# A change to a kernel

A Trainium2 kernel in raw Bass. Each change is traced through the code before it is run; then its result is given, and at the end why.

## The inputs

The reference program's inputs, by name, type and shape:

~~~text
x: float32 [4, 256, 256]
ctx_1024: float32 [4, 256, 128]
g_xattn: float32 [2]
g_ffn: float32 [2]
L0_xattn_Wq: float32 [128, 128]
L0_xattn_bq: float32 [128]
L0_xattn_Wk: float32 [128, 128]
L0_xattn_bk: float32 [128]
L0_ffn_gate_w: float32 [1408, 256]
L0_ffn_down_w: float32 [256, 704]
L0_ffn_gate_norm_w: float32 [256]
L0_ffn_down_norm_w: float32 [704]
L1_xattn_Wq: float32 [256, 2048]
L1_xattn_Wk: float32 [128, 2048]
L1_xattn_Wv: float32 [128, 2048]
L1_xattn_Wo: float32 [2048, 256]
L1_xattn_gq: float32 [128]
L1_xattn_gk: float32 [128]
L1_ffn_gate_w: float32 [64, 256]
L1_ffn_gu_w: float32 [64, 128, 256]
L1_ffn_dp_w: float32 [64, 256, 64]
L1_ffn_sh_gate_w: float32 [64, 256]
L1_ffn_sh_up_w: float32 [64, 256]
L1_ffn_sh_down_w: float32 [256, 64]
L1_ffn_sh_gate1_w: float32 [1, 256]
~~~

## The kernel

This version passes the check below. Parts that the changes do not touch are left out, as marked.

~~~python
from contextlib import ExitStack
import concourse.bass as bass
from concourse import mybir
F32 = mybir.dt.float32
F32R = mybir.dt.float32r
BF16 = mybir.dt.bfloat16
ALU = mybir.AluOpType
ACT = mybir.ActivationFunctionType
AX = mybir.AxisListType
P = 128
BATCH, SEQ, HID, CDIM = 4, 256, 256, 128
TOK = BATCH * SEQ
TILES = TOK // P
KH = HID // P
# ... lines 15 to 22 left out
EPAIRS = EXPERTS // 2
# ... lines 24 to 32 left out
def flamingo_kernel(nc, x_tok, ctx_tok, ctxT, qk0, bias0, gains, gate_wT, down_wT, down_tail,
                    norm_g1, norm_g2, gqk, head_qk, head_vo, router_w, expert_w, shared_w,
                    shared_down, outT, w_rows):
    with ExitStack() as ctx:
# ... lines 37 to 40 left out
        pairs = [ctx.enter_context(nc.psum_tensor(f"bank{2 * i}", [P, 2, 512], F32)) for i in range(4)]
        bank = [pairs[i // 2][:, i % 2, :] for i in range(8)]
# ... lines 43 to 56 left out
        tg = sb("tg", [P, 4])
# ... lines 58 to 112 left out
        l_hvo, l_out = [sem("l_hvo0"), sem("l_hvo1")], sem("l_out")
# ... lines 114 to 160 left out
        PIECES = (slice(0, SEQ), slice(SEQ, 2 * SEQ), slice(2 * SEQ, 4 * SEQ))
# ... lines 162 to 208 left out
        inter_hi, inter_lo = sd("inter_hi", [P, 2, 512], F32R), sd("inter_lo", [P, 2, 512], F32R)
        s_hi, s_lo = sd("s_hi", [P, KH, 2, EI], F32R), sd("s_lo", [P, KH, 2, EI], F32R)
        sdn_hi, sdn_lo = sd("sdn_hi", [P, HID], F32R), sd("sdn_lo", [P, HID], F32R)
        xT_end = sd("xT_end", [P, KH, TOK])
        final = sd("final", [P, 2, 2, 512])
# ... lines 214 to 222 left out
        t_G, t_U, t_SU, t_W, t_D, t_F, a_silu, a_Ihi, a_Ehi, v_mul1, v_mul2, v_Ilo, v_Elo, v_out = (sem(n) for n in (
            "t_G", "t_U", "t_SU", "t_W", "t_D", "t_F", "a_silu", "a_Ihi", "a_Ehi", "v_mul1", "v_mul2", "v_Ilo", "v_Elo",
            "v_out"))
        GB, UB = 6, 7
        ACC = [[0, 4], [1, 5]]
# ... lines 228 to 232 left out
        def bank4(i):
            return bank[i][:, :].rearrange("p (a n) -> p a n", a=2)
# ... lines 235 to 240 left out
        e_hi, e_lo = front_hi, front_lo
# ... lines 242 to 244 left out
        def split_mm(pe, out, l_hi, l_lo, r_hi_, r_lo_, start, stop):
            pe.matmul(out, l_hi, r_hi_, start=start, stop=False, skip_group_check=True)
            pe.matmul(out, l_hi, r_lo_, start=False, stop=False, skip_group_check=True)
            return pe.matmul(out, l_lo, r_hi_, start=False, stop=stop, skip_group_check=True)
        @block.sync
        def _(sp):
# ... lines 251 to 277 left out
            load_qk(2)
            sp.wait_ge(v_Wlo, 2)
            load_qk(3)
            load_vo(3)
            load_vo(4)
            sp.wait_ge(v_Wlo, 3)
            load_qk(4)
            load_vo(5)
            load_vo(6)
            load_vo(7)
            sp.wait_ge(v_Wlo, 4)
            load_qk(5)
            sp.wait_ge(v_Wlo, 5)
            load_qk(6)
            sp.wait_ge(g_Wlo, 1)
            load_qk(PAIRS - 1)
            for q in range(2):
                sp.wait_ge(g_Wlo, 4 + 3 * q)
                sp.dma_start(e_raw(q), expert_w[q]).then_inc(l_exp[q], 16)
            sp.wait_ge(t_M, PAIRS)
            sp.dma_start(e_raw(2), expert_w[2]).then_inc(l_exp[2], 16)
            def spread_rows(r, e, t):
                for h in range(2):
                    row = w_rows[bass.ds(e * 2 + h, 1), t * 512:(t + 1) * 512].rearrange("a n -> (a n)")
                    sp.dma_start(w_all[h * EI:(h + 1) * EI, r, :],
                                 row.partition_broadcast(EI)).then_inc(l_wall[r], 16)
            def keep_rows(half):
                sp.wait_ge(a_wk, half + 1)
                sp.dma_start(w_rows[:, half * 512:(half + 1) * 512], w_keep[0:EXPERTS, half, :]).then_inc(l_wrows, 16)
                sp.wait_ge(l_wrows, half * 16 + 16)
            def load_expert(r, e):
                sp.dma_start(e_raw(r),
                             expert_w[bass.ds(e, 1)].rearrange("a p n -> (a p) n")).then_inc(l_exp[r], 16)
            keep_rows(0)
            sp.wait_ge(t_K, GROUPS)
            for q in range(2):
                spread_rows(q, q, 0)
            sp.wait_ge(t_Y, 2 * (GROUPS - PAIRS + 4))
            load_expert(3, 3)
            for q in range(2, 4):
                spread_rows(q, q, 0)
            def first_half(q, r):
                sp.wait_ge(v_Elo, q - 5)
                load_expert(r, q)
                sp.wait_ge(v_mul2, q - 3)
                spread_rows(r, q, 0)
            for q in range(4, 6):
                sp.wait_ge(g_Elo, q - 3)
                load_expert(q - 4, q)
                sp.wait_ge(v_mul2, q - 3)
                spread_rows(q - 4, q, 0)
            for q in range(6, 24):
                first_half(q, q % 4)
            keep_rows(1)
            def move_x(a, b):
                to = xT_end[32 * (b % 4):32 * (b % 4) + 32, b // 4, :].rearrange("p (t n) -> p t n", t=TILES)
                sp.dma_start(to[:, :, 32 * a:32 * a + 32],
                             x_blocks[32 * a:32 * a + 32, :, 32 * b:32 * b + 32]).then_inc(l_xT, 16)
            for q in range(24, EPAIRS):
                first_half(q, q % 4)
                if q >= EPAIRS - 4:
                    sp.wait_ge(v_xT, 4)
                    move_x(q % 4, 0)
            def second_half(e, r):
                sp.wait_ge(v_Elo, e + (EPAIRS - 5))
                load_expert(r, e)
                sp.wait_ge(v_mul2, e + (EPAIRS - 3 if isinstance(e, int) and e < 4 else EPAIRS - 1))
                spread_rows(r, e, 1)
            for e in range(16):
                second_half(e, e % 4)
                if e < 12:
                    move_x(2 * e % 4, 1 + e // 2)
                    move_x(2 * e % 4 + 1, 1 + e // 2)
                else:
                    move_x(e % 4, 7)
            with sp.Fori(4, EPAIRS // 4 - 1) as i:
                for r in range(4):
                    second_half(i * 4 + r, r)
            for hb in range(2):
                sp.wait_ge(v_out, hb + 1)
# ... lines 358 to 367 stand in the diff
            pool.memset(ident[:, :], 0.0).then_inc(pool_const, 1)
            pool.memset(minus_half[:, :], -0.5).then_inc(pool_const, 1)
            pool.memset(minus_magic[:, :], -MAGIC).then_inc(pool_const, 1)
            pool.wait_ge(pool_const, 4)
            pool.affine_select(out=ident[:, :], in_=ident[:, :], compare_op=ALU.not_equal, fill=1.0, base=0,
                               pattern=[[-1, P]], channel_multiplier=1).then_inc(pool_const, 1)
            def power(asked, k, src, dst, n, done):
                pool.wait_ge(asked, k + 1)
                pool.tensor_tensor(dst, src, minus_half[:, 0:n], ALU.pow).then_inc(done, 1)
            def both_w(p):
                pool.wait_ge(l_hqk[p % 2], (p // 2) * 16 + 16)
                link_g(pool, pool.tensor_scalar(w_hi(p), raw[:, p % 2, :], 1.0, 0.0, ALU.mult, ALU.add))
                pool.tensor_tensor(w_lo(p), raw[:, p % 2, :], f(w_hi(p)), ALU.subtract).then_inc(g_Wlo, 1)
            def low_w(p, piece):
                c = slice(piece * 2 * P, (piece + 1) * 2 * P)
                pool.wait_ge(a_Whi, p)
                pool.tensor_tensor(w_lo(p)[:, c], raw[:, p % 2, c], f(w_hi(p)[:, c]),
                                   ALU.subtract).then_inc(g_Wlo, 1)
            def root_0(b):
                c = slice(2 * b, 2 * b + 2)
                pool.wait_ge(v_pw1, b + 1)
                pool.tensor_scalar(negm[:, c], mv[:, c, 0], -1.0, 0.0, ALU.mult, ALU.add)
                pool.tensor_scalar(vare[:, c], mv[:, c, 1], 1.0, EPS, ALU.mult, ALU.add).then_inc(g_va0, 1)
            def power_0(b):
                c = slice(2 * b, 2 * b + 2)
                pool.wait_ge(g_va0, b + 1)
                pool.tensor_tensor(rstd[:, c], vare[:, c], minus_half[:, 0:2], ALU.pow).then_inc(g_pw1, 1)
            def root_1(b):
                c = slice(2 * b, 2 * b + 2)
                pool.wait_ge(v_pw2, b + 1)
                pool.tensor_scalar(tinyB[:, 0, c], mv[:, c, 1], 1.0 + EPS, EPS * EPS, ALU.mult,
                                   ALU.add).then_inc(g_pw2, 1)
            def power_1(b):
                c = slice(2 * b, 2 * b + 2)
                pool.wait_ge(g_pw2, 2 * b + 1)
                pool.tensor_tensor(tinyB[:, 1, c], tinyB[:, 0, c], minus_half[:, 0:2], ALU.pow).then_inc(g_pw2, 1)
            def root_2(b):
                c = slice(2 * b, 2 * b + 2)
                pool.wait_ge(a_h1, 2 * b + 2)
                pool.tensor_scalar(tinyB[:, 5, c], sumh[:, c], 1.0 / INTER, EPS, ALU.mult, ALU.add).then_inc(g_pw3, 1)
            def power_2(b):
                c = slice(2 * b, 2 * b + 2)
                pool.wait_ge(g_pw3, 2 * b + 1)
                pool.tensor_tensor(tinyB[:, 6, c], tinyB[:, 5, c], minus_half[:, 0:2], ALU.pow).then_inc(g_pw3, 1)
            def root_3(b):
                c = slice(2 * b, 2 * b + 2)
                pool.wait_ge(v_pw1, b + BATCH + 1)
                pool.tensor_scalar(negm[:, c], mv[:, c, 0], -1.0, 0.0, ALU.mult, ALU.add)
                pool.tensor_scalar(vare[:, c], mv[:, c, 1], 1.0, EPS, ALU.mult, ALU.add).then_inc(g_va0, 1)
            def power_3(b):
                c = slice(2 * b, 2 * b + 2)
                pool.wait_ge(g_va0, b + BATCH + 1)
                pool.tensor_tensor(rstd[:, c], vare[:, c], minus_half[:, 0:2], ALU.pow).then_inc(g_pw1, 1)
            def scale_gain(gain, loaded):
                pool.wait_ge(loaded, 16)
                pool.tensor_scalar(gain[:, :], gain[:, :], GAIN, 0.0, ALU.mult, ALU.add).then_inc(g_gain, 1)
            def scale_back_1(b):
                c = slice(2 * b, 2 * b + 2)
                pool.wait_ge(v_sc1, b + 1)
                if b == 0:
                    pool.wait_ge(v_abs, 1)
                    pool.tensor_scalar(wsk[:, 0:1], wsc[:, 0:1], 1.0 / (127.0 * GAIN), 0.0, ALU.mult, ALU.add)
                pool.tensor_tensor(tinyB[:, 8, c], tinyB[:, 3, c], tinyB[:, 1, c], ALU.mult).then_inc(g_sc1, 1)
            def limit_1(b):
                c = slice(2 * b, 2 * b + 2)
                pool.wait_ge(g_sc1, 2 * b + 1)
                pool.tensor_scalar(tinyB[:, 4, c], tinyB[:, 8, c], 127.0, wsk[:, 0:1], ALU.max,
                                   ALU.mult).then_inc(g_sc1, 1)
            def scale_back_2(b):
                c = slice(2 * b, 2 * b + 2)
                pool.wait_ge(v_sc2, 2 * b + 2)
                if b == 0:
                    pool.wait_ge(v_abs, 3)
                    pool.wait_ge(a_tg, 1)
                    pool.tensor_scalar(wsk[:, 1:2], wsc[:, 1:2], 1.0 / (127.0 * GAIN), tg[:, 2:3], ALU.mult, ALU.mult)
                pool.tensor_tensor(tinyB[:, 9, c], amax2[:, c], tinyB[:, 6, c], ALU.mult).then_inc(g_sc2, 1)
            def limit_2(b):
                c = slice(2 * b, 2 * b + 2)
                pool.wait_ge(g_sc2, 2 * b + 1)
                pool.tensor_scalar(tinyB[:, 7, c], tinyB[:, 9, c], 127.0, wsk[:, 1:2], ALU.max,
                                   ALU.mult).then_inc(g_sc2, 1)
            def normalise_0(i):
                pool.wait_ge(g_pw1, i // 2 + 1)
                pool.tensor_scalar(u[:, i, :], x[:, i, :], negm[:, i:i + 1], rstd[:, i:i + 1], ALU.add,
                                   ALU.mult).then_inc(g_u0, 1)
            def normalise_1(i):
                pool.wait_ge(g_pw1, i // 2 + BATCH + 1)
                pool.tensor_scalar(u[:, i, :], x[:, i, :], negm[:, i:i + 1], rstd[:, i:i + 1], ALU.add,
                                   ALU.mult).then_inc(g_u1, 1)
            def round_gate(k):
                pool.wait_ge(v_abs, 2)
                pool.tensor_scalar(gate_raw[:, k, :], gate_raw[:, k, :], wsi[:, 0:1], MAGIC, ALU.mult,
                                   ALU.add).then_inc(g_gr, 1)
# ... lines 461 to 619 left out
            def shared_gate(half):
                pool.wait_ge(a_wexp, 2 * half + 2)
                wait(pool, t_wk, half)
                link_g(pool, pool.tensor_scalar(shg[:, :], shg[:, :], 0.5, 0.5, ALU.mult, ALU.add))
                link_g(pool, pool.tensor_scalar(shcat[:, :, 0].bitcast(F32R), shg[:, :], 1.0, 0.0, ALU.mult, ALU.add))
                pool.tensor_tensor(shcat[:, :, 1].bitcast(F32R), shg[:, :], shcat[:, :, 0],
                                   ALU.subtract).then_inc(g_sg, 1)
            for g in range(AHEAD, GROUPS):
# ... lines 628 to 658 left out
                if g in (27, 29):
                    pool.wait_ge(a_Ehi, q + 1)
                    pool.tensor_tensor(e_lo[:, q, :], e_raw(q), f(e_hi[:, q, :]),
# ... lines 662 to 674 left out
        def _(pe):
# ... lines 676 to 694 left out
            def query_key(i, h, bk):
                c = PIECES[h]
                pe.matmul(bank[bk][:, 0:c.stop - c.start], wqk0[:, i, :], ctxT_raw[:, c],
                          start=True, stop=True).then_inc(t_qkA, 1)
            def warm():
                pe.wait_ge(pool_const, 1)
                for _ in range(9):
                    pe.matmul(bank[4][:, 0:P], ones[:, :], ones[:, :], start=True, stop=True)
# ... lines 703 to 728 left out
            def sum_abs(parts, bk):
                pe.wait_ge(a_abs, parts[-1] + 1)
                for c in parts:
                    mm = pe.matmul(bank[bk][:, 0:1], ones[:, :], absum[:, c:c + 1], start=c == parts[0],
                                   stop=c == parts[-1], skip_group_check=True)
                mm.then_inc(t_abs, 1)
            def turn_q1(i, bk):
                pe.wait_ge(v_r1, i + 1)
                for k in range(KH):
                    mm = pe.transpose(bank[bk][:, k * P:(k + 1) * P], w1[:, i, k * P:(k + 1) * P], ident[:, :])
                mm.then_inc(t_q1, 1)
            def half_up(i, c0, done):
                for c in (c0, c0 + 1):
                    for k in range(KH):
                        mm = pe.matmul(bank[c][:, 0:HALF], qT[:, i % 2, k, :],
# ... lines 744 to 754 left out
            def turn_q2(i, bk):
                pe.wait_ge(v_r2, i + 1)
                for k in range(KI):
                    n = P if k < 5 else TAIL
                    to, c = bk + k // 4, k % 4
                    mm = pe.transpose(bank[to][0:n, c * P:(c + 1) * P], w2[:, i, k * P:k * P + n], ident[:, :])
                mm.then_inc(t_q2, 1)
            def down(i, bk2):
                pe.wait_ge(a_q2, i + 1)
                for k in range(KI):
                    n = P if k < 5 else TAIL
                    mm = pe.matmul(bank[bk2][:, HID:2 * HID], hT[0:n, i % 2, k, :], down_t[0:n, k, :],
                                   start=k == 0, stop=k == KI - 1)
                mm.then_inc(t_y2, 1)
            def project(out, lhs_hi, lhs_lo, c, p, w0, k, last):
                return split_mm(pe, out, lhs_hi[:, c:c + P], lhs_lo[:, c:c + P], w_hi(p)[:, w0:w0 + 256],
# ... lines 771 to 809 left out
            def scores(n):
                pe.wait_ge(v_Qlo, n + 1)
                pe.wait_ge(v_Klo, n + 1)
                for h in range(2):
                    wait(pe, a_exp, n * 4 - 2 + 2 * h)
                    for t in range(2):
                        c = slice(t * P, (t + 1) * P)
                        mm = split_mm(pe, bank4(SBK[h])[:, t, :], qh[:, h, n % 2, c], ql[:, h, n % 2, c],
# ... lines 818 to 832 left out
            def values(g):
# ... lines 834 to 838 left out
                for j in range(2):
                    mm = split_mm(pe, bank4(OBK), ctx_hi[:, 2 * b + j, :], ctx_lo[:, 2 * b + j, :],
                                  attT_hi[:, :, j, :], attT_lo[:, :, j, :], j == 0, j == 1)
                mm.then_inc(t_O, 1)
            def output(g, h):
# ... lines 844 to 849 left out
                for t in range(2):
                    c = slice(t * P, (t + 1) * P)
                    mm = split_mm(pe, bank4(YBK)[:, t, :], o_hi[:, h, c], o_lo[:, h, c],
# ... lines 853 to 855 left out
            def keep_busy(bk, times):
                for _ in range(times):
                    pe.matmul(bank[bk][:, :], ctxT_hi[:, 0:P], ctxT_hi[:, 0:512], start=True, stop=True)
# ... lines 859 to 877 left out
            def turn_weights(half, bk):
                pe.wait_ge(g_sg, 2 + half)
                wait(pe, v_wt, 3 * half)
                for i in range(4):
                    mm = pe.transpose(bank[bk][0:EXPERTS + 2, i * P:(i + 1) * P], chosen_all[:, i, :], ident[:, :])
# ... lines 883 to 889 left out
            def gate_mm(par, t, bk, part, done):
                for k in range(KH):
                    c = part * 256 + k * P
                    mm = split_mm(pe, bank[bk][:, :], e_hi[:, par, c:c + P], e_lo[:, par, c:c + P],
# ... lines 894 to 896 left out
            def experts_down(par, slot, t, s, start=False):
                pe.wait_ge(v_Ilo, s + 1)
                for hb in range(2):
                    c = 512 + hb * P
                    mm = split_mm(pe, bank[ACC[hb][t]][:, :], e_hi[:, par, c:c + P], e_lo[:, par, c:c + P],
                                  inter_hi[:, slot, :], inter_lo[:, slot, :], start, False)
# ... lines 903 to 1164 left out
                if g == 30:
                    pe.wait_ge(v_Klo, GROUPS)
                    gate_mm(0, 0, UB, 1, t_U)
            pe.wait_ge(g_Elo, 2)
            gate(1, 0, 1)
            output(GROUPS - 1, 0)
            output(GROUPS - 1, 1)
            up(1, 0, 1)
            pe.wait_ge(a_exp, 4 * GROUPS)
            experts_down(0, 0, 0, 0, True)
            def step(par, slot, t, s, q):
                pe.wait_ge(v_Elo, q - 1)
                gate(par, t, s)
                up(par, t, s)
            for q in range(2, 24):
                step(q % 4, q % 2, 0, q, q)
                experts_down((q - 1) % 4, (q - 1) % 2, 0, q - 1)
                if q in (8, 11):
                    pe.wait_ge(v_Tlo, 2 * GROUPS)
                    turn_rows_2(2 + q // 11, TBK[q // 11])
                if q == 12:
                    router(1, 0, 2)
                    router(1, 1, 3)
                if q == 20:
                    turn_weights(1, 3)
            with pe.Fori(6, EPAIRS // 4) as i:
                for r in range(4):
                    step(r, r % 2, 0, i * 4 + r, i * 4 + r)
                    experts_down((r - 1) % 4, (r - 1) % 2, 0, i * 4 + r - 1)
            def shared_up(t, bk):
                for k in range(KH):
                    mm = split_mm(pe, bank[bk][:, :], s_hi[:, k, :, :], s_lo[:, k, :, :],
                                  xnT_hi[:, k, t * 512:(t + 1) * 512], xnT_lo[:, k, t * 512:(t + 1) * 512],
                                  k == 0, k == KH - 1)
                mm.then_inc(t_SU, 1)
            def shared_gain(t):
                pe.matmul(bank[2 + t][:, :], ones_r[EXPERTS:EXPERTS + 2, :],
                          shT[EXPERTS:EXPERTS + 2, t * 512:(t + 1) * 512], start=True,
                          stop=True).then_inc(t_W, 1)
            def shared_down_mm(slot, t, s, start):
                pe.wait_ge(v_Ilo, s + 1)
                for hb in range(2):
                    c = slice(hb * P, (hb + 1) * P)
                    pe.matmul(bank[ACC[hb][t]][:, :], sdn_hi[:, c], inter_hi[:, slot, :], start=start, stop=False,
                              skip_group_check=True)
                    mm = pe.matmul(bank[ACC[hb][t]][:, :], sdn_lo[:, c], inter_hi[:, slot, :], start=False,
                                   stop=t == 0, skip_group_check=True)
                    mm.then_inc(t_F, 1)
            pe.wait_ge(a_wk, 3)
            shared_gain(0)
            shared_gain(1)
            pe.wait_ge(g_rw, 6)
            pe.wait_ge(a_silu, EPAIRS)
            shared_up(0, GB)
            pe.wait_ge(v_mul1, EPAIRS)
            shared_up(1, UB)
            experts_down(3, 1, 0, EPAIRS - 1)
            for e in range(4):
                q, s = EPAIRS + e, EPAIRS + 2 + e
                if e == 0:
                    pe.wait_ge(v_mul1, EPAIRS + 1)
                step(e, e % 2, 1, s, q)
                if e == 0:
                    shared_down_mm(0, 0, EPAIRS, False)
                    pe.wait_ge(v_mul2, EPAIRS + 2)
                    shared_down_mm(1, 1, EPAIRS + 1, True)
                else:
                    experts_down(e - 1, (e - 1) % 2, 1, s - 1)
            with pe.Fori(1, EPAIRS // 4 - 1) as i:
                for r in range(4):
                    s = i * 4 + (EPAIRS + 2 + r)
                    step(r, r % 2, 1, s, i * 4 + (EPAIRS + r))
                    experts_down((r - 1) % 4, (r - 1) % 2, 1, s - 1)
            for r in range(3):
                q = 2 * EPAIRS - 4 + r
                step(r, r % 2, 1, q + 2, q)
                experts_down((r - 1) % 4, (r - 1) % 2, 1, q + 1)
            def last_up(cols, bk, part, done):
                for k in range(KH):
                    c = part * 256 + k * P
                    mm = split_mm(pe, bank[bk][:, 0:256], e_hi[:, 3, c:c + P], e_lo[:, 3, c:c + P],
                                  xnT_hi[:, k, cols], xnT_lo[:, k, cols], k == 0, k == KH - 1)
                mm.then_inc(done, 1)
            def last_down(hb):
                c = 512 + hb * P
                for half in range(2):
                    cols = slice(half * 256, (half + 1) * 256)
                    pe.wait_ge(v_Ilo, 2 * EPAIRS + 2 + half)
                    mm = split_mm(pe, bank[ACC[hb][1]][:, cols], e_hi[:, 3, c:c + P], e_lo[:, 3, c:c + P],
                                  inter_hi[:, 1, cols], inter_lo[:, 1, cols], False, half == 1)
                mm.then_inc(t_F, 1)
            pe.wait_ge(v_Elo, 2 * EPAIRS - 2)
            pe.wait_ge(a_silu, 2 * EPAIRS + 1)
            last_up(slice(512, 768), GB, 0, t_G)
            pe.wait_ge(v_mul1, 2 * EPAIRS + 1)
            last_up(slice(512, 768), UB, 1, t_U)
            last_up(slice(768, 1024), 2, 0, t_G)
            last_up(slice(768, 1024), 3, 1, t_U)
            experts_down(2, 0, 1, 2 * EPAIRS)
            last_down(0)
            last_down(1)
        @block.scalar
        def _(act):
            def copy_rows(k, j, bk):
                act.wait_ge(t_u, k + 1)
                act.activation(xnT_hi[:, :, j * 256:(j + 1) * 256], bank4(bk), ACT.Copy).then_inc(a_u, 1)
            def copy_rows_0(b, bk):
                act.wait_ge(t_u0, b + 1)
                act.activation(xT[:, :, b * 256:(b + 1) * 256], bank4(bk), ACT.Copy).then_inc(a_x0, 1)
            def copy_qk(i, h, k, bk):
                act.wait_ge(t_qkA, k + 1)
                if k == 0:
                    act.wait_ge(l_small, 32)
                c = PIECES[h]
                act.activation(qkA[:, i, c], bank[bk][:, 0:c.stop - c.start], ACT.Identity,
                               bias=bqk[:, i:i + 1]).then_inc(a_qkA, 1)
            def exp_A(b, bk):
                act.wait_ge(v_mA, b + 1)
                for m in range(2):
                    act.activation(attA[:, b, m, :], bank4(bk)[:, m, :], ACT.Exp, bias=nmA[:, b, m:m + 1],
                                   accum_out=sumA[:, b, m:m + 1]).then_inc(a_eA, 1)
            def copy_att(b, bk):
                act.wait_ge(t_aA, b + 1)
                wait(act, t_oA, b - 1)
                act.activation(attT_A[:, b % 2, :, :], bank4(bk), ACT.Copy).then_inc(a_aA, 1)
            def split_w(p):
                act.wait_ge(l_hqk[p % 2], (p // 2) * 16 + 16)
                act.activation(w_hi(p), raw[:, p % 2, :], ACT.Copy).then_inc(a_Whi, 1)
            def square_k(n, bk):
                act.wait_ge(a_rawK, n + 1)
                for c in range(4):
                    sq = bank[bk][:, c * D:(c + 1) * D]
                    act.activation(sq, sq, ACT.Square,
                                   accum_out=ssq[:, n % 2, 4 + c:5 + c]).then_inc(a_sqK, 1)
            def copy_q1(i, bk):
                act.wait_ge(t_q1, i + 1)
                wait(act, t_z1, i - 1)
                act.activation(qT[:, i % 2, :, :].rearrange("p k n -> p (k n)"), bank[bk][:, 0:HID], ACT.Identity,
                               bias=minus_magic[:, 0:1]).then_inc(a_q1, 1)
            def turn_gate(k):
                act.wait_ge(g_gr, k + 1)
                act.activation(gate_t[:, k, :], gate_raw[:, k, :], ACT.Sign, bias=minus_magic[:, 0:1]).then_inc(a_gw, 1)
            def silu_0(i):
                act.wait_ge(t_y1, i + 1)
                if i == 0:
                    act.wait_ge(a_abs, 3)
                act.wait_ge(g_sc1, i // 2 * 2 + 2)
                wait(act, v_h1, i - 1)
                act.activation(silu_g[:, i % 2, :].rearrange("p (c n) -> p c n", c=2), pairs[0][:, :, 0:HALF],
                               ACT.Silu, scale=tinyB[:, 4, i:i + 1]).then_inc(a_s1, 1)
            def square_h(i):
                act.wait_ge(v_h1, i + 1)
                wait(act, a_h1, i)
                act.activation(junk[:, :], h_raw[:, i % 2, :], ACT.Square, accum_out=sumh[:, i:i + 1]).then_inc(a_h1, 1)
            def copy_q2(i, bk):
                act.wait_ge(t_q2, i + 1)
                wait(act, t_y2, i - 1)
                act.activation(hT[:, i % 2, :, :].rearrange("p k n -> p (k n)"),
                               pairs[bk // 2][:, :, :].rearrange("p a n -> p (a n)")[:, 0:KI * P],
                               ACT.Identity, bias=minus_magic[:, 0:1]).then_inc(a_q2, 1)
            def raw_q(n, bk=QBK):
                act.wait_ge(t_Q, n + 1)
                wait(act, t_TQ, n - 1)
                act.activation(q_raw[:, n % 2, :, :, :].rearrange("p t h d -> p (t h d)"), bank[bk][:, :],
                               ACT.Copy).then_inc(a_rawQ, 1)
            def square_q(n, bk=QBK):
                act.wait_ge(a_rawQ, n + 1)
                wait(act, v_mq, n - 1)
                for c in range(4):
                    sq = bank[bk][:, c * D:(c + 1) * D]
                    act.activation(sq, sq, ACT.Square,
                                   accum_out=ssq[:, n % 2, c:c + 1]).then_inc(a_sqQ, 1)
            def raw_k(n, bk=KBK):
                act.wait_ge(t_K, n + 1)
                wait(act, t_TK, n - 1)
                act.activation(k_raw[:, n % 2, :, :, :].rearrange("p t h d -> p (t h d)"), bank[bk][:, :],
# ... lines 1341 to 1371 left out
            def high_m(p, bk=KBK):
# ... lines 1373 to 1377 left out
                act.activation(m_hi[:, p, :, :], bank4(bk), ACT.Copy, scale=tg[:, 1:2]).then_inc(a_Mhi, 1)
            def whole_m(p, bk):
                act.wait_ge(t_M, p + 1)
                act.activation(m_raw[:, p, :, :], bank4(bk), ACT.Copy, scale=tg[:, 1:2]).then_inc(a_Mhi, 1)
# ... lines 1382 to 1385 left out
            def keep_rows(half, bk):
                act.wait_ge(t_wk, half + 1)
                act.activation(w_keep[0:EXPERTS + 2, half, :], bank[bk][0:EXPERTS + 2, :], ACT.Copy).then_inc(a_wk, 1)
# ... lines 1389 to 1392 left out
            def split_e(q):
                act.wait_ge(l_exp[q % 4], (q // 4) * 16 + 16)
                act.activation(e_hi[:, q % 4, :], e_raw(q % 4), ACT.Copy).then_inc(a_Ehi, 1)
            def silu(slot, s, q):
                act.wait_ge(t_G, q + 1)
                wait(act, v_mul1, s - 1)
                act.activation(gate_s[:, slot, :], bank[GB][:, :], ACT.Silu).then_inc(a_silu, 1)
            def high_inter(slot, s):
                act.wait_ge(v_mul2, s + 1)
                act.activation(inter_hi[:, slot, :], inter[:, slot, :], ACT.Copy).then_inc(a_Ihi, 1)
            def silu_shared(slot, s, t, bk):
                act.wait_ge(t_SU, t + 1)
                act.wait_ge(v_mul1, s - 1)
                act.activation(gate_s[EI:P, slot, :], bank[bk][0:EI, :], ACT.Silu).then_inc(a_silu, 1)
            def high_shared(slot, s):
                act.wait_ge(v_mul2, s + 1)
                act.activation(inter_hi[EI:P, slot, :], inter[EI:P, slot, :], ACT.Copy).then_inc(a_Ihi, 1)
# ... lines 1410 to 1412 left out
            def gates():
                act.wait_ge(l_small, 32)
                act.activation(tg[:, :], gains_raw[:, :], ACT.Tanh).then_inc(a_tg, 1)
# ... lines 1416 to 1433 left out
            def load_table(function):
                act.activation(spare[:, :], tg[:, 0:1], function)
# ... lines 1436 to 1647 left out
            def step(r, slot, s, q, expert_turn):
# ... lines 1649 to 1652 left out
                act.activation(e_hi[:, (r + 2) % 4, :], e_raw((r + 2) % 4), ACT.Copy).then_inc(a_Ehi, 1)
# ... lines 1654 to 1657 left out
            for q in range(2, 24):
                if q == 17:
                    silu(1, q, q)
                    weight_exps(1)
                    act.activation(spare[:, :], tg[:, 0:1], ACT.Silu)
# ... lines 1663 to 1682 left out
            for e in range(4):
                q, s = EPAIRS + e, EPAIRS + 2 + e
                silu(e % 2, s, q)
                if e < 2:
                    act.wait_ge(t_F, 2 * e + 2)
# ... lines 1688 to 1701 left out
            def last_silu(half, bk, s):
                cols = slice(half * 256, (half + 1) * 256)
                act.wait_ge(t_G, 2 * EPAIRS + half)
                act.wait_ge(v_mul1, 2 * EPAIRS)
                act.activation(gate_s[:, 1, cols], bank[bk][:, 0:256], ACT.Silu).then_inc(a_silu, 1)
            def last_high(half, s):
                cols = slice(half * 256, (half + 1) * 256)
                act.wait_ge(v_mul2, s + 1)
                act.activation(inter_hi[:, 1, cols], inter[:, 1, cols], ACT.Copy).then_inc(a_Ihi, 1)
# ... lines 1711 to 1716 left out
        def _(dve):
# ... lines 1718 to 1733 left out
            def ask_rstd(i0, i1, asked):
                dve.tensor_scalar(vare[:, i0:i1], mv[:, i0:i1, 1], EPS, None, ALU.add).then_inc(asked, 1)
# ... lines 1736 to 1739 left out
            def low_rows(k, j, bk):
                dve.wait_ge(a_u, k + 1)
                c = slice(j * 256, (j + 1) * 256)
# ... lines 1743 to 1762 left out
            def add_A(b, bk):
# ... lines 1764 to 1767 left out
                dve.scalar_tensor_tensor(xb, bank4(bk), tg[:, 0:1], xb, ALU.mult, ALU.add).then_inc(v_xA, 1)
# ... lines 1769 to 1780 left out
            def absmax_1(b):
                c = slice(2 * b, 2 * b + 2)
                dve.wait_ge(v_tg, 2 * b + 2)
                dve.tensor_reduce(T[:, 3, c], w1[:, c, :], AX.X, ALU.max, apply_absolute_value=True).then_inc(v_am, 1)
            def inv_max_1(b):
                c = slice(2 * b, 2 * b + 2)
                dve.wait_ge(v_am, 2 * b + 1)
                dve.reciprocal(T[:, 10, c], T[:, 3, c]).then_inc(v_am, 1)
            def scales_1(b):
                c = slice(2 * b, 2 * b + 2)
# ... lines 1791 to 1794 left out
            def round_1(i):
                dve.wait_ge(v_sc1, i // 2 + 1)
                dve.tensor_scalar(w1[:, i, :], w1[:, i, :], T[:, 2, i:i + 1], MAGIC, ALU.mult,
                                  ALU.add).then_inc(v_r1, 1)
            def weight_scale(i, bk, n):
                dve.wait_ge(t_abs, i + 1)
                dve.tensor_scalar(wsc[:, i:i + 1], bank[bk][:, 0:1], 1.0 / n, EPS, ALU.mult,
# ... lines 1802 to 1805 left out
            def round_down():
                dve.wait_ge(v_abs, 4)
                dve.tensor_scalar(down_raw[:, :, :], down_raw[:, :, :], wsi[:, 1:2], MAGIC, ALU.mult,
                                  ALU.add).then_inc(v_dr, 1)
# ... lines 1810 to 1825 left out
            def inv_max_2(b):
                c = slice(2 * b, 2 * b + 2)
                dve.wait_ge(v_amax, 2 * b + 2)
                dve.reciprocal(T[:, 11, c], amax2[:, c]).then_inc(v_sc2, 1)
            def scales_2(b):
                c = slice(2 * b, 2 * b + 2)
# ... lines 1832 to 1835 left out
            def round_2(i):
                dve.wait_ge(v_sc2, i // 2 * 2 + 2)
                dve.tensor_scalar(w2[:, i, :], w2[:, i, :], sc2[:, i:i + 1], MAGIC, ALU.mult,
                                  ALU.add).then_inc(v_r2, 1)
            def add_down(i, bk2):
                dve.wait_ge(t_y2, i + 1)
                dve.wait_ge(g_sc2, i // 2 * 2 + 2)
                dve.scalar_tensor_tensor(x[:, i, :], bank[bk2][:, HID:2 * HID], T[:, 7, i:i + 1], x[:, i, :],
                                         ALU.mult, ALU.add).then_inc(v_xB, 1)
# ... lines 1845 to 1852 left out
            def first_mean_k(n):
                dve.wait_ge(a_sqK, n * 4 + 4)
                wait(dve, g_rk, n)
                dve.tensor_scalar(msq[:, 4:8], ssq[:, n % 2, 4:8], 1.0 / D, EPS, ALU.mult, ALU.add).then_inc(v_mk, 1)
# ... lines 1857 to 1864 left out
            def mean_k(n):
# ... lines 1866 to 1868 left out
                for c in range(4):
                    k = k_raw[:, n % 2, c // 2, c % 2, :]
                    dve.tensor_tensor_reduce(out=k_sq[:, c // 2, c % 2, :], in0=k, in1=k, scale=1.0, scalar=0.0,
                                             op0=ALU.mult, op1=ALU.add,
# ... lines 1873 to 1875 left out
                dve.tensor_scalar(msq[:, 4:8], ssq[:, n % 2, 4:8], 1.0 / D, EPS, ALU.mult, ALU.add).then_inc(v_mk, 1)
            def mean_q(n):
                dve.wait_ge(a_sqQ, n * 4 + 4)
                wait(dve, g_rq, n)
                dve.tensor_scalar(msq[:, 0:4], ssq[:, n % 2, 0:4], 1.0 / D, EPS, ALU.mult, ALU.add).then_inc(v_mq, 1)
# ... lines 1881 to 1897 left out
            def add_output(b):
                dve.wait_ge(t_Y, 16 * b + 16)
                xb = x[:, 2 * b:2 * b + 2, :]
                dve.tensor_tensor(xb, bank4(YBK), xb, ALU.add).then_inc(v_Y, 1)
# ... lines 1902 to 1904 left out
            def low_m(p, bk=KBK):
                dve.wait_ge(a_Mhi, p + 1)
                dve.scalar_tensor_tensor(m_lo[:, p, :, :], bank4(bk), tg[:, 1:2], f(m_hi[:, p, :, :]), ALU.mult,
                                         ALU.subtract).then_inc(v_Mlo, 1)
            def take_logits(half, j, bk):
# ... lines 1910 to 1913 left out
                dve.tensor_tensor(logits[:, 2 * j:2 * j + 2, :], bank4(bk)[:, :, LOGC:2 * LOGC],
                                  logits[:, 2 * j:2 * j + 2, :], ALU.add).then_inc(v_log, 1)
# ... lines 1916 to 1931 left out
            def sum_weights(half):
                dve.wait_ge(a_wexp, 2 * half + 2)
                link(dve, dve.tensor_tensor(chosen[:, :, :], chosen[:, :, :], wexp[:, :, :], ALU.mult))
                link(dve, dve.tensor_reduce(wsum[:, :], chosen[:, :, :], AX.X, ALU.add))
# ... lines 1936 to 1940 left out
            def low_e(q):
                dve.wait_ge(a_Ehi, q + 1)
                dve.tensor_tensor(e_lo[:, q % 4, :], e_raw(q % 4), f(e_hi[:, q % 4, :]),
                                  ALU.subtract).then_inc(v_Elo, 1)
            def split_m(p):
                dve.wait_ge(a_Mhi, p + 1)
                link(dve, dve.tensor_scalar(m_hi[:, p, :, :], m_raw[:, p, :, :], 1.0, 0.0, ALU.mult, ALU.add))
                dve.tensor_tensor(m_lo[:, p, :, :], m_raw[:, p, :, :], f(m_hi[:, p, :, :]),
                                  ALU.subtract).then_inc(v_Mlo, 1)
            def times_up(slot, s, q):
                dve.wait_ge(a_silu, s + 1)
                dve.wait_ge(t_U, q + 1)
                dve.tensor_tensor(prod[:, slot, :], gate_s[:, slot, :], bank[UB][:, :],
                                  ALU.mult).then_inc(v_mul1, 1)
            def shared_times_up(slot, s, bk):
                dve.wait_ge(a_silu, s + 1)
                dve.tensor_tensor(prod[EI:P, slot, :], gate_s[EI:P, slot, :], bank[bk][EI:P, :],
                                  ALU.mult).then_inc(v_mul1, 1)
            def times_shared(slot, s, t):
# ... lines 1960 to 1962 left out
                dve.tensor_tensor(inter[EI:P, slot, :], prod[EI:P, slot, :], bank[2 + t][EI:P, :],
                                  ALU.mult).then_inc(v_mul2, 1)
            def low_shared(slot, s):
                dve.wait_ge(a_Ihi, s + 1)
                dve.tensor_tensor(inter_hi[0:EI, slot, :], inter[EI:P, slot, :], f(inter_hi[EI:P, slot, :]),
                                  ALU.subtract).then_inc(v_Ilo, 1)
# ... lines 1969 to 1973 left out
            def low_inter(slot, s):
                dve.wait_ge(a_Ihi, s + 1)
                dve.tensor_tensor(inter_lo[:, slot, :], inter[:, slot, :], f(inter_hi[:, slot, :]),
                                  ALU.subtract).then_inc(v_Ilo, 1)
# ... lines 1978 to 2271 left out
            def low_parts(r, slot, s, expert):
                low_inter(slot, s)
                dve.wait_ge(a_Ehi, expert + 1)
                dve.tensor_tensor(e_lo[:, (r + 2) % 4, :], e_raw((r + 2) % 4), f(e_hi[:, (r + 2) % 4, :]),
# ... lines 2276 to 2283 left out
            def finish(t):
                for hb in range(2):
                    dve.wait_ge(t_F, 4 * t + hb + 1)
                    dve.scalar_tensor_tensor(final[:, hb, t, :], bank[ACC[hb][t]][:, :], tg[:, 3:4],
                                             xT_end[:, hb, t * 512:(t + 1) * 512], ALU.mult, ALU.add).then_inc(v_out, 1)
            for q in range(2, 24):
                products(q, q % 2, q, q, q // 4)
                if q in (2, 3, 4, 5):
                    link(dve, tile_stats(q + 2, q + 3))
                if q == 5:
                    ask_rstd(4, TILES, v_pw1)
                if q == 6:
                    dve.wait_ge(g_pw1, 2 * BATCH + 3)
                if q in (6, 7, 9, 10):
                    normalise(q - 2 - q // 9, q - 1 - q // 9)
                if q == 14:
                    best_eight(1)
                if q == 15:
                    shift_logits()
                if q == 16:
                    choose()
                if q == 18:
                    sum_weights(1)
                if q == 19:
                    weights()
                if q in (20, 21, 22, 23):
                    t = slice(2 * (q - 20), 2 * (q - 20) + 2)
                    dve.transpose(x_blocks[:, t, :], x[:, t, :]).then_inc(v_xT, 1)
                low_parts(q, q % 2, q, q + 2)
                if q in (8, 11):
                    low_rows(6 + q // 11, 2 + q // 11, TBK[q // 11])
                if q in (12, 13):
                    take_logits(1, q - 12, q - 10)
            with dve.Fori(6, EPAIRS // 4) as i:
                for r in range(4):
                    step(r, r % 2, i * 4 + r, i * 4 + r, i * 4 + (r + 2), i)
            shared_times_up(0, EPAIRS, GB)
            times_shared(0, EPAIRS, 0)
            shared_times_up(1, EPAIRS + 1, UB)
            low_shared(0, EPAIRS)
            times_shared(1, EPAIRS + 1, 1)
            low_shared(1, EPAIRS + 1)
            for e in range(4):
                q, s = EPAIRS + e, EPAIRS + 2 + e
                step(e, e % 2, s, q, q + 2, q // 4)
            with dve.Fori(1, 5) as i:
                for r in range(4):
                    step(r, r % 2, i * 4 + (EPAIRS + 2 + r), i * 4 + (EPAIRS + r), i * 4 + (EPAIRS + r + 2),
                         i + EPAIRS // 4)
            dve.wait_ge(l_xT, 32 * 16)
            finish(0)
            with dve.Fori(5, EPAIRS // 4 - 1) as i:
                for r in range(4):
                    step(r, r % 2, i * 4 + (EPAIRS + 2 + r), i * 4 + (EPAIRS + r), i * 4 + (EPAIRS + r + 2),
                         i + EPAIRS // 4)
            for r in range(3):
                q = 2 * EPAIRS - 4 + r
                if r < 2:
                    step(r, r % 2, q + 2, q, q + 2, q // 4)
                else:
                    last_steps(r, r % 2, q + 2, q, q // 4)
            def last_loaded(half, s):
                cols = slice(half * 256, (half + 1) * 256)
                dve.wait_ge(a_silu, s + 1)
                dve.wait_ge(l_wall[3], EPAIRS // 2 * 32)
                dve.tensor_tensor(prod[:, 1, cols], gate_s[:, 1, cols], w_all[:, 3, cols], ALU.mult).then_inc(v_mul1, 1)
            def last_up(half, bk, s):
                cols = slice(half * 256, (half + 1) * 256)
                dve.wait_ge(v_mul1, s + 1)
                dve.wait_ge(t_U, 2 * EPAIRS + half)
                dve.wait_ge(a_Ihi, 2 * EPAIRS)
                dve.tensor_tensor(inter[:, 1, cols], prod[:, 1, cols], bank[bk][:, 0:256], ALU.mult).then_inc(v_mul2, 1)
            def last_low(half, s):
                cols = slice(half * 256, (half + 1) * 256)
                dve.wait_ge(a_Ihi, s + 1)
                dve.tensor_tensor(inter_lo[:, 1, cols], inter[:, 1, cols], f(inter_hi[:, 1, cols]),
                                  ALU.subtract).then_inc(v_Ilo, 1)
            last_loaded(0, 2 * EPAIRS + 1)
            last_up(0, UB, 2 * EPAIRS + 1)
            last_loaded(1, 2 * EPAIRS + 2)
# ... lines 2364 to 2370 stand in the diff
    from concourse.bass_utils import run_bass_kernel_spmd
    a = {k: np.asarray(v) for k, v in inputs.items()}
    def tiles(v):
        return v.reshape(TILES, P, v.shape[-1]).transpose(1, 0, 2)
    def parts(v):
        return v.reshape(-1, P, v.shape[-1]).transpose(1, 0, 2)
    ctx2 = a["ctx_1024"].reshape(TOK, CDIM)
    wq = a["L1_xattn_Wq"].reshape(KH, P, PAIRS, 2, D).transpose(2, 1, 0, 3, 4).reshape(PAIRS, P, 512)
    wk = a["L1_xattn_Wk"].reshape(P, PAIRS, 2 * D).transpose(1, 0, 2)
    wv = a["L1_xattn_Wv"].reshape(CDIM, PAIRS, 2, D).transpose(1, 3, 2, 0).reshape(PAIRS, D, 2 * CDIM)
    wo = a["L1_xattn_Wo"].reshape(PAIRS, 2, D, HID).transpose(0, 2, 1, 3).reshape(PAIRS, D, 2 * HID)
    gu = a["L1_ffn_gu_w"].reshape(EPAIRS, 2, 2, EI, KH, P).transpose(0, 5, 2, 4, 1, 3).reshape(EPAIRS, P, 512)
    dp = a["L1_ffn_dp_w"].reshape(EPAIRS, 2, HID, EI).transpose(0, 1, 3, 2).reshape(EPAIRS, P, HID)
    router = np.concatenate([a["L1_ffn_gate_w"], a["L1_ffn_sh_gate1_w"],
                             np.zeros((1, HID), np.float32)], 0).T
    downT = a["L0_ffn_down_w"].T
    arrays = {
        "x_tok": tiles(a["x"].reshape(TOK, HID)),
        "ctx_tok": tiles(ctx2),
        "ctxT": ctx2.T,
        "qk0": np.stack([a["L0_xattn_Wq"].T, a["L0_xattn_Wk"].T], 1),
        "bias0": np.stack([a["L0_xattn_bq"], a["L0_xattn_bk"]], 1),
        "gains": np.broadcast_to(np.concatenate([a["g_xattn"], a["g_ffn"]])[None, :], (P, 4)),
        "gate_wT": parts(a["L0_ffn_gate_w"].T),
        "down_wT": parts(downT[:5 * P]),
        "down_tail": downT[5 * P:],
        "norm_g1": a["L0_ffn_gate_norm_w"],
        "norm_g2": a["L0_ffn_down_norm_w"],
        "gqk": np.stack([a["L1_xattn_gq"], a["L1_xattn_gk"]], 1),
        "head_qk": np.concatenate([wq, wk], 2),
        "head_vo": np.concatenate([wv, wo], 2),
        "router_w": parts(router),
        "expert_w": np.concatenate([gu, dp], 2),
        "shared_w": np.stack([parts(a["L1_ffn_sh_gate_w"].T), parts(a["L1_ffn_sh_up_w"].T)], 1),
        "shared_down": a["L1_ffn_sh_down_w"].T,
    }
    arrays = {k: np.ascontiguousarray(v) for k, v in arrays.items()}
    nc = bacc.Bacc("TRN2", target_bir_lowering=False, num_devices=1)
    aps = [nc.dram_tensor(f"in_{k}", v.shape, mybir.dt.from_np(v.dtype), kind="ExternalInput").ap()
           for k, v in arrays.items()]
    out = nc.dram_tensor("outT", (KH, P, TOK), F32, kind="ExternalOutput").ap()
    w_rows = nc.dram_tensor("w_rows", (EXPERTS, TOK), F32, kind="Internal").ap()
    flamingo_kernel(nc, *aps, out, w_rows)
    r = run_bass_kernel_spmd(nc, [{f"in_{k}": v for k, v in arrays.items()}], core_ids=[0])
    outT = r.results[0]["outT"]
    return np.ascontiguousarray(outT.reshape(HID, TOK).T).reshape(BATCH, SEQ, HID)
~~~

## The check

Each version is built for the chip and then run in the instruction-level simulator with its race detector on. The run must end, and the outputs must be finite and agree with the reference within bounds. A version can fail by a data race, a semaphore race, a deadlock, NaN or inf, wrong values, a read of memory that it has not written, or a refusal by the build. The simulator fills memory that was never written with NaN and refuses most reads of bytes that still belong to an earlier tile.

## Change 1, to the kernel above

~~~diff
--- before.py
+++ after.py
@@ -358,10 +358,13 @@
                 sp.dma_start(outT[hb, :, 0:512], final[:, hb, 0, :]).then_inc(l_out, 16)
             for e in range(EPAIRS - 4, EPAIRS):
                 second_half(e, e % 4)
-            for hb in range(2):
-                sp.wait_ge(v_out, 2 + hb + 1)
-                sp.dma_start(outT[hb, :, 512:1024], final[:, hb, 1, :]).then_inc(l_out, 16)
-            sp.wait_ge(l_out, 64)
+            sp.wait_ge(v_out, 3)
+            sp.dma_start(outT[0, :, 512:1024], final[:, 0, 1, :]).then_inc(l_out, 16)
+            for half in range(2):
+                sp.wait_ge(v_out, 4 + half)
+                sp.dma_start(outT[1, :, 512 + half * 256:768 + half * 256],
+                             final[:, 1, 1, half * 256:(half + 1) * 256]).then_inc(l_out, 16)
+            sp.wait_ge(l_out, 80)
         @block.gpsimd
         def _(pool):
             pool.memset(ones[:, :], 1.0).then_inc(pool_const, 1)
@@ -2364,7 +2367,15 @@
             last_up(1, 3, 2 * EPAIRS + 2)
             last_low(0, 2 * EPAIRS + 1)
             last_low(1, 2 * EPAIRS + 2)
-            finish(1)
+            dve.wait_ge(t_F, 5)
+            dve.scalar_tensor_tensor(final[:, 0, 1, :], bank[ACC[0][1]][:, :], tg[:, 3:4],
+                                     xT_end[:, 0, 512:1024], ALU.mult, ALU.add).then_inc(v_out, 1)
+            dve.wait_ge(t_F, 6)
+            for half in range(2):
+                cols = slice(half * 256, (half + 1) * 256)
+                dve.scalar_tensor_tensor(final[:, 1, 1, cols], bank[ACC[1][1]][:, cols], tg[:, 3:4],
+                                         xT_end[:, 1, 512 + half * 256:768 + half * 256],
+                                         ALU.mult, ALU.add).then_inc(v_out, 1)
 def kernel(**inputs):
     import numpy as np
     import concourse.bacc as bacc
~~~

### Trace

1. Hunks in order.
Hunk 1 (SP tail): replaces the two stores of `final[:, hb, 1, :]` by one store for hb=0 (waits `v_out` 3) and two half stores for hb=1 (waits `v_out` 4 and 5). The last wait on `l_out` goes from 64 to 80. Touches `outT[0/1, :, 512:1024]`, `final`, `v_out`, `l_out`.
Hunk 2 (DVE tail): replaces `finish(1)` by three `scalar_tensor_tensor` instructions, one of 512 columns from `bank[ACC[0][1]]` and two of 256 columns from `bank[ACC[1][1]]`. Touches `t_F` (5, 6), `v_out`, banks 4 and 5, `xT_end`, `tg`, `final`.

2. Banks. `ACC = [[0, 4], [1, 5]]` gives `ACC[0][1]` = 4 and `ACC[1][1]` = 5, both slices of `pairs[2]`. `finish(1)` read the same banks through `bank[ACC[hb][t]]` with t=1.

3. Count of `t_F`. In `shared_down_mm`, `mm.then_inc(t_F, 1)` lies inside the `hb` loop, so each call adds 2. The call with t=0 gives 1 and 2, the call with t=1 gives 3 and 4. `last_down(0)` increments once after its `half` loop (5), and `last_down(1)` once (6). The removed waits were `4 * t + hb + 1` at t=1, which are 5 and 6. The new lines `dve.wait_ge(t_F, 5)` and `dve.wait_ge(t_F, 6)` carry the same values. The tail of `experts_down` is left out; the constants 5 and 6 of the passing code agree with the count from the printed lines.

4. Can DVE read bank 4 while PE still writes it? The increment to 5 sits on the last matmul of `last_down(0)`, half 1. The Trainium skill, page "PSUM — Partial Sum Buffer", states that matmuls start and complete in program order, and that an increment attached to a matmul itself, as here, fires on its completion. `experts_down(2, 0, 1, 2 * EPAIRS)` and both halves of `last_down(0)` are therefore complete at 5. After that PE writes only bank 5, in `last_down(1)`, a different bank from the one DVE reads.

5. Can a half read of bank 5 overlap a PE write to the other half? Different columns of one bank would still collide. Both new half instructions stand behind the single `dve.wait_ge(t_F, 6)`, which precedes the `half` loop. Value 6 comes from the last matmul of `last_down(1)`, the last PE instruction printed. No PE write to bank 5 follows it, so neither half is read early.

6. Other engines on banks 4 and 5. ACT's last printed helpers, `last_silu` and `last_high`, read a bank passed as `bk` and SBUF. PE's `last_up` fills GB=6, UB=7, 2 and 3. The ACT call lines 1711 to 1716 are left out. `last_down` waits for `v_Ilo` up to `2 * EPAIRS + 3`, which follows `last_low`, `a_Ihi`, `v_mul2`, `v_mul1` and `a_silu`. The ACT bank reads in that chain have ended before `t_F` reaches 5.

7. Count of `v_out`. `finish(0)` gives 1 and 2. The new instructions give 3 (hb=0), 4 (hb=1, cols 0:256) and 5 (hb=1, cols 256:512). All increments come from DVE, attached to the writing instruction. The PSUM page calls the VectorE queue strict FIFO; that speaks of issue. Could value 4 be met by half 1 finishing before half 0? The Trainium skill, page "VectorE: DVE Perf Modes", describes one streaming pipeline in which a later op may start early and read stale data, and it describes no later op finishing first. Both halves have equal length and stream through that same pipe. The value 3 likewise belongs to the 512-column instruction, which is issued before the wait on `t_F` 6.

8. SP pairing, by hand.
- `wait_ge(v_out, 3)`: stores `final[:, 0, 1, :]` to `outT[0, :, 512:1024]`, [128, 512] on both sides.
- half=0: waits for 4, stores `final[:, 1, 1, 0:256]` to `outT[1, :, 512:768]`. DVE wrote it from bank 5 cols 0:256 and `xT_end[:, 1, 512:768]`.
- half=1: waits for 5, stores `final[:, 1, 1, 256:512]` to `outT[1, :, 768:1024]`. DVE wrote it from bank 5 cols 256:512 and `xT_end[:, 1, 768:1024]`.
Token offsets agree with `last_up(slice(512, 768), ...)` and `slice(768, 1024)`. The largest index is 1024 = `TOK`, so every slice is in bounds. The three stores cover tokens 512 to 1023 of both rows once each.

9. DMA read beside a DVE write. The half-0 store reads columns 0:256 of `final[:, 1, 1, :]` while DVE may write columns 256:512. In the partition row these are fp32 elements 1536 to 1791 against 1792 to 2047, which are disjoint bytes of SBUF. The hb=0 store reads elements 512 to 1023, apart from both. DRAM destinations are disjoint as well, so the stores need no order among themselves.

10. Count of `l_out`. Two stores for t=0 give 32, three new stores give 48, total 80. The old constant 64 was four stores of 16. Could 80 be met by different increments? Five DMAs share the semaphore, and the Trainium skill, page "DMA: Bandwidth & Descriptors", warns that a partial count on a shared semaphore can pass before a given DMA has landed. Here the only printed wait is for the full total of all five, which needs every increment. It is reachable, since `v_out` reaches 5.

11. Operands. Each new instruction has one PSUM tensor input, one SBUF tensor input, a [128, 1] fp32 pointer scalar and an fp32 SBUF output, all from partition 0. Shapes are [128, 256] throughout for the halves. Bank 5 offset 256 elements is 1024 bytes, aligned. Each DMA row is a contiguous 1024 bytes, issued from SP with no cast. No allocation and no semaphore is added.

12. Writers of the inputs. `xT_end` is filled by `move_x`: 4 calls, then 12 × 2, then 4, total 32, matching `dve.wait_ge(l_xT, 32 * 16)` earlier on the same DVE stream. `tg` is written in `gates()` and already read by DVE in `add_A`; the DVE wait for it is left out, and the read keeps its place in the stream.

13. DVE neighbours. Before the new block stands `last_low(1, ...)`, which writes `inter_lo`; none of the three reads it. The three write disjoint parts of `final` and none reads `final`, so no read-after-write or overlapping write exists among them. The removed block carried only the two `t_F` waits, both kept.

14. Deadlock. PE waits on `v_Ilo` from instructions that precede the new DVE block. SP's `second_half` loads precede its new waits, and no engine but SP, in its last wait, waits for `l_out`. No cycle forms.

15. Weighing. No fault was found in counts, banks, bounds or values; the arithmetic per element is unchanged. The riskiest new access is the half-0 store reading `final[:, 1, 1, 0:256]` while DVE writes the neighbouring half. It is closed by `sp.wait_ge(v_out, 4 + half)` and by the disjoint columns, with `dve.wait_ge(t_F, 6)` guarding bank 5. The version is expected to pass.

Verdict before the run: it passes the check (chance of passing: 95 in 100).

### Result

The version passed the check. It also gave the right result on a Trainium2 chip.

## Why change 1 passed

A near version failed with a data race:

~~~text
PsumBankConflict: PSUM bank conflict (core 0): DVE READ(bank4) and the earlier PE WRITE(bank4) both use PSUM bank 4, partitions 0-31, and nothing orders them: the earlier instruction is PE instruction #3583 and engine DVE is only synchronized with PE instructions through #3577.
Prior Instruction I-5306 :  PE Matmult out=[dt.float32@bank4_set+256:[[1024, 128], [1, 256]]] in=[dt.float32r@inter_hi_set+768:[[1024, 128], [1, 256]], dt.float32r@front_lo_set+2816:[[3840, 128], [1, 128]]] start_tensor_calc=False stop_tensor_calc=True tile_size=(128, 128) tile_position=(0, 0)  update:S[t_F]++1
[cut]
~~~

From that version to this one (the hunks that bear on the fault; one other is left out):

~~~diff
--- before.py
+++ after.py
@@ -1248,11 +1249,12 @@
                                   xnT_hi[:, k, cols], xnT_lo[:, k, cols], k == 0, k == KH - 1)
                 mm.then_inc(done, 1)
-            def last_down(half):
-                cols = slice(half * 256, (half + 1) * 256)
-                pe.wait_ge(v_Ilo, 2 * EPAIRS + 2 + half)
-                for hb in range(2):
-                    c = 512 + hb * P
-                    split_mm(pe, bank[ACC[hb][1]][:, cols], e_hi[:, 3, c:c + P], e_lo[:, 3, c:c + P],
-                             inter_hi[:, 1, cols], inter_lo[:, 1, cols], False, True).then_inc(t_F, 1)
+            def last_down(hb):
+                c = 512 + hb * P
+                for half in range(2):
+                    cols = slice(half * 256, (half + 1) * 256)
+                    pe.wait_ge(v_Ilo, 2 * EPAIRS + 2 + half)
+                    mm = split_mm(pe, bank[ACC[hb][1]][:, cols], e_hi[:, 3, c:c + P], e_lo[:, 3, c:c + P],
+                                  inter_hi[:, 1, cols], inter_lo[:, 1, cols], False, half == 1)
+                mm.then_inc(t_F, 1)
             pe.wait_ge(v_Elo, 2 * EPAIRS - 2)
             pe.wait_ge(a_silu, 2 * EPAIRS + 1)
@@ -2366,11 +2368,13 @@
             last_low(0, 2 * EPAIRS + 1)
             last_low(1, 2 * EPAIRS + 2)
+            dve.wait_ge(t_F, 5)
+            dve.scalar_tensor_tensor(final[:, 0, 1, :], bank[ACC[0][1]][:, :], tg[:, 3:4],
+                                     xT_end[:, 0, 512:1024], ALU.mult, ALU.add).then_inc(v_out, 1)
+            dve.wait_ge(t_F, 6)
             for half in range(2):
                 cols = slice(half * 256, (half + 1) * 256)
-                for hb in range(2):
-                    dve.wait_ge(t_F, 4 + 2 * half + hb + 1)
-                    dve.scalar_tensor_tensor(final[:, hb, 1, cols], bank[ACC[hb][1]][:, cols], tg[:, 3:4],
-                                             xT_end[:, hb, 512 + half * 256:768 + half * 256],
-                                             ALU.mult, ALU.add).then_inc(v_out, 1)
+                dve.scalar_tensor_tensor(final[:, 1, 1, cols], bank[ACC[1][1]][:, cols], tg[:, 3:4],
+                                         xT_end[:, 1, 512 + half * 256:768 + half * 256],
+                                         ALU.mult, ALU.add).then_inc(v_out, 1)
 def kernel(**inputs):
     import numpy as np
~~~

The weak place is the split read of bank 5. DVE now reads `bank[ACC[1][1]][:, cols]` in two halves. The deciding rule is in the Trainium skill, page "PSUM — Partial Sum Buffer": two engines on one bank and quadrant collide even at different columns. The message applies the same rule.

`dve.wait_ge(t_F, 6)` stands before the `half` loop. In `last_down(hb)`, `mm.then_inc(t_F, 1)` follows both halves, so 5 means bank 4 is finished and 6 means bank 5 is.

The near version had `last_down(half)`, which incremented per bank and half: 5 for bank 4 columns 0:256, 6 for bank 5, 7 for bank 4 columns 256:512, 8 for bank 5. Its first read, behind `dve.wait_ge(t_F, 4 + 2 * half + hb + 1)`, waited for 5 only. The message fits. The named writer I-5306 has its output at `bank4_set+256` and increments `t_F`, so it is the half-1 matmul into bank 4. It is #3583, six matmuls (two `split_mm` calls) after #3577, the last one DVE was synchronized with. The reader is the half-0 read of bank 4, since the half-1 read waits for 7, the increment of that very write. The half-0 read shares the bank with that write but none of its columns.

`sp.wait_ge(l_out, 80)` counts five stores of 16.

The trace in hindsight. The forecast was right. Step 5 decided it, resting on the `t_F` count of step 3 and the bank argument of step 4. One detail of step 11 is false: rows of 1024 bytes hold only for the two half stores, while the store of `final[:, 0, 1, :]` has rows of 2048 bytes. It does not bear on the result.

Step 3 rested partly on the left-out tail of `experts_down`. Step 6 rested on the left-out ACT calls, and step 12 on the left-out DVE wait for `tg`. Step 7 argued the order of the two `v_out` increments partly from what the page does not describe.

The simulator pass shows that the race detector accepted these four points. The chip run gave right values, which does not prove the order in general.

To carry over. When a PSUM evacuation is split into column halves, check that the semaphore value waited on covers the last matmul into that bank, not merely into those columns. Recount the store semaphore's final total when stores are added.
